# A change to a kernel

A Trainium2 kernel in Tile for eight cores. Each change is traced through the code before it is run; then its result is given, and at the end why.

## The inputs

From the reference program:

~~~python
kernel_name = 'mk_adaln_ffn_d1_seqx_r8_67c5cd'
~~~

The reference program's inputs, by name, type and shape, before any split over the cores:

~~~text
x: bfloat16 [64, 32, 512]
cond_512: bfloat16 [64, 64]
L0_cond_weights: bfloat16 [4, 32, 32, 3]
L0_cond_biases: bfloat16 [4, 32]
L0_cond_mod_w: bfloat16 [4, 32, 64]
L0_cond_mod_b: bfloat16 [4, 32]
L0_ffn_lora_A: bfloat16 [8, 16, 512]
L0_ffn_lora_B: bfloat16 [8, 512, 16]
L0_ffn_W: bfloat16 [512, 512]
L0_ffn_bias: bfloat16 [512]
L0_ffn_lora_weights: bfloat16 [8]
~~~

## The kernel

This version passes the check below.

~~~python
import numpy as np
import ml_dtypes
from concourse import mybir
from concourse.libnrt import (TRN2_NUM_CORES_PER_NODE, PhysicalAddress,
                              get_dma_mask_from_physical, logical_to_physical_core_id)
BF = mybir.dt.bfloat16
F32 = mybir.dt.float32
NODE = TRN2_NUM_CORES_PER_NODE
ALU = mybir.AluOpType
ACTF = mybir.ActivationFunctionType
EPS = 1e-8 * 288.0
BLUR = (0.125, 0.375, 0.375, 0.125)
def input_shard_spec():
    sh = ("core_a", "core_b", "hbm")
    return {"x": (sh, None, None), "cond_512": (sh, None)}
def bc(ap, axis, n):
    v = ap.unsqueeze(axis)
    shape = list(v.shape)
    shape[axis] = n
    return v.broadcast_to(shape)
def _consts():
    e32 = np.eye(32)
    ca = np.zeros((4, 32, 9, 32))
    for m in range(8):
        for k in range(3):
            if 0 <= m - k < 4:
                ca[k, :, m, :] = BLUR[m - k] * e32
    cu = np.zeros((4, 32, 5, 4, 32))
    for a in range(4):
        p, o = ((1, 0), (0, 1), (1, 1), (0, 2))[a]
        for i in range(3):
            for k in range(3):
                j = k - p - 1 + 2 * i
                if 0 <= j < 4:
                    cu[k, :, i + o, a, :] = 2 * BLUR[j] * e32
    sel = np.zeros((96, 3, 128))
    delta = np.zeros((96, 8))
    for s in range(8):
        for t in range(3):
            sel[t * 8 + s, 0, t] = 1
            sel[40 + t * 8 + s, 1, 125 + t] = 1
        sel[80 + s, 0, 3:] = 1
        sel[80 + s, 1, :125] = 1
        sel[80 + s, 2, :] = 1
    for r in range(88):
        delta[r, r % 8] = 1
    pat = np.zeros((128, 47))
    pat[:, 0:20] = 2.0
    pat[:, 0] = pat[:, 19] = 1.75
    pat[:, 22] = 2.0
    pat[:, 23:39] = 1.0
    pat[:, 41:47] = 1.0
    bfl = ml_dtypes.bfloat16
    early = ca.reshape(128, 288)[:96].astype(bfl)
    mid = np.concatenate([cu.reshape(128, 640), pat], 1)[:96].astype(bfl)
    late = np.concatenate([sel.reshape(96, 384), delta], 1).astype(bfl)
    return early, mid, late
def kernel(tc, ins, outs):
    nc = tc.nc
    x, style, out = ins["x"], ins["cond_512"], outs[0]
    cw, cbias = ins["L0_cond_weights"], ins["L0_cond_biases"]
    mw, mb = ins["L0_cond_mod_w"], ins["L0_cond_mod_b"]
    lA, lB = ins["L0_ffn_lora_A"], ins["L0_ffn_lora_B"]
    W, fbias, lw = ins["L0_ffn_W"], ins["L0_ffn_bias"], ins["L0_ffn_lora_weights"]
    np_early, np_mid, np_late = _consts()
    NE, NM, NL = np_early.shape[1], np_mid.shape[1], np_late.shape[1]
    d_early = nc.inline_tensor(np_early, name="k_early")
    d_mid = nc.inline_tensor(np_mid, name="k_mid")
    d_late = nc.inline_tensor(np_late, name="k_late")
    outr = out.rearrange("(b s) c l -> (s c) b l", s=4)
    V, SC, G, PE, SP = nc.vector, nc.scalar, nc.gpsimd, nc.tensor, nc.sync
    with tc.sbuf_pool(name="sb", bufs=1) as sb, tc.psum_pool(name="ps", bufs=1) as pp:
        ps = [pp.tile([128, 512], F32, name=f"ps{i}") for i in range(8)]
        def T(name, shape, dt=BF):
            return sb.tile(shape, dt, name=name)
        def flat(ap):
            return ap.rearrange("p a s -> p (a s)")
        wl = T("wl", [128, 32, 3])
        mwn = T("mwn", [128, 128])
        styn = T("styn", [128, 128])
        mwT = T("mwT", [65, 4, 4, 32])
        styT = T("styT", [65, 8])
        early = T("early", [96, NE])
        mid = T("mid", [96, NM])
        late = T("late", [96, NL])
        xed = T("xed", [32, 8, 14])
        xst = T("xst", [96, 8, 518])
        wn = T("wn", [128, 4, 512])
        an = T("an", [128, 512])
        bn = T("bn", [128, 8, 4, 16])
        lwc = T("lwc", [128, 1])
        bcol = T("bcol", [32, 4])
        xn = T("xn", [128, 2, 512])
        mine = T("mine", [128, 2, 512])
        identt = T("identt", [128, 128])
        onesq = T("onesq", [128, 128])
        ident = identt[:]
        i32 = identt[0:32, 0:32]
        ca = early[0:96, :]
        cu = mid[0:96, 0:640].rearrange("p (b m) -> p b m", b=5)
        pat1, pat2 = mid[0:32, 640:663], mid[0:32, 663:687]
        epsc = T("epsc", [128, 2], F32)
        r2 = T("r2", [128, 8, 32])
        r0 = T("r0", [128, 7, 32])
        r1 = T("r1", [128, 10, 32])
        xe = T("xe", [128, 16, 8])
        y0 = T("y0", [128, 16, 8])
        zt = T("zt", [128, 24, 8])
        wq = T("wq", [128, 2, 16, 8])
        lmask = T("lmask", [128, 2], F32)
        wt = T("wt", [96, 128])
        wtsq = T("wtsq", [96, 4, 4, 32])
        s32 = T("s32", [128, 4, 8], F32)
        s2 = T("s2", [128, 4, 8])
        sq = T("sq", [128, 4, 8], F32)
        d2 = T("d2", [128, 8], F32)
        g3 = T("g3", [128, 8], F32)
        g2 = T("g2", [128, 8], F32)
        g1 = T("g1", [128, 8], F32)
        sq10 = T("sq10", [128, 8], F32)
        E = T("E", [96, 2, 3, 4, 32])
        As = T("As", [128, 2, 4, 32])
        Ap = T("Ap", [128, 2, 2, 4, 32])
        Bp = T("Bp", [128, 2, 2, 4, 32])
        Dp = T("Dp", [128, 2, 2, 4, 32])
        fw = T("fw", [128, 480])
        fu = T("fu", [128, 288])
        bf32 = T("bf32", [32, 4], F32)
        bq = T("bq", [128, 4, 8])
        sb1 = T("sb1", [32, 8], F32)
        be1 = T("be1", [32, 23, 8], F32)
        bq2 = T("bq2", [128, 24, 8])
        b3p = T("b3p", [128, 12, 8])
        tmp2 = T("tmp2", [32, 23, 8], F32)
        S = T("S", [96, 8, 32])
        fb = T("fb", [128, 512])
        xnb = T("xnb", [128, 2, 512], F32)
        yc = T("yc", [128, 2, 4, 128], F32)
        lw2 = T("lw2", [128, 1], F32)
        FT = T("FT", [128, 4, 512])
        bo = T("bo", [128, 4, 128])
        bT = T("bT", [128, 512])
        q3c = T("q3c", [128, 2], F32)
        d3c = T("d3c", [128, 2], F32)
        yT = T("yT", [128, 2, 4, 128])
        wz = T("wz", [128, 128])
        pw, pq = ps[0], ps[1]
        ch = [ps[2], ps[3]]
        xr = x.rearrange("s c l -> c s l")
        Wr = W.rearrange("(b o) l -> o b l", o=128)
        def rr(t, b, n=4):
            return flat(t[:, b:b + n, :])
        def sc4(g, h, m):
            return bc(bc(g[:, 4 * h:4 * h + 4], 1, m), 3, 32)
        def msv(P, m):
            return P.rearrange("p (m s o) -> p m s o", m=m, s=4)
        def warm(n):
            for _ in range(n):
                PE.matmul(out=ps[7][:, 0:128], lhsT=wz[:], rhs=wz[:], start=True, stop=True)
        def ld_xst(h):
            for j in range(3):
                SP.dma_start(out=xst[32 * j:32 * j + 32, 4 * h:4 * h + 4, 4 - j:516 - j], in_=xr[:, 4 * h:4 * h + 4, :])
        def loads():
            V.memset(wz[:], 0.0)
            V.memset(styn[:], 0.0)
            V.memset(mwn[:, 64:128], 0.0)
            V.memset(onesq[:], 1.0)
            V.memset(epsc[:], EPS)
            V.memset(styT[:], 1.0)
            V.memset(xst[:, :, 0:4], 0.0)
            V.memset(xst[:, :, 514:518], 0.0)
            SP.dma_start(out=mwn[:, 0:64], in_=mw.rearrange("l c d -> (l c) d"))
            SP.dma_start(out=flat(wl[:]), in_=cw.rearrange("l o c k -> (l o) (c k)"))
            SP.dma_start(out=styn[0:8, 0:64], in_=style[:, :])
            SP.dma_start(out=mwT[64:65], in_=bc(mb[:, :].unsqueeze(0), 2, 4))
            SP.dma_start(out=early[:], in_=d_early[:, :])
            SP.dma_start(out=mid[:], in_=d_mid[:, :])
            SP.dma_start(out=bn[:].rearrange("p n q r -> p n (q r)"), in_=lB.rearrange("n (p q) r -> p n (q r)", q=4))
            SP.dma_start(out=wn[:, :, 0:256], in_=Wr[:, :, 0:256])
            SP.dma_start(out=lwc[:], in_=bc(lw[:], 1, 16), allow_slow_non_contiguous=True)
            SP.dma_start(out=an[:], in_=lA.rearrange("n r l -> (n r) l"))
            SP.dma_start(out=wn[:, :, 256:512], in_=Wr[:, :, 256:512])
            ld_xst(0)
            SP.dma_start(out=late[:], in_=d_late[:, :])
            ld_xst(1)
            SP.dma_start(out=fb[:], in_=fbias[:].partition_broadcast(128))
            for b in range(2):
                SP.dma_start(out=xn[:, b], in_=x[4 * b:4 * b + 4].rearrange("s c l -> (s c) l"))
        def early_consts():
            SC.activation(epsc[:, 1:2], epsc[:, 0:1], ACTF.Sqrt)
            G.affine_select(out=identt[:], in_=onesq[:], pattern=[[-1, 128]], compare_op=ALU.is_equal, fill=0.0,
                            base=0, channel_multiplier=1)
            V.memset(r2[:], 0.0)
            V.memset(r0[:], 0.0)
            V.memset(r1[:], 0.0)
            G.dma_start(out=bcol[:], in_=cbias.rearrange("l c -> c l"), allow_slow_non_contiguous=True)
            G.dma_start(out=xed[:, :, 0:7], in_=xr[:, :, 0:7], allow_slow_non_contiguous=True)
            G.dma_start(out=xed[:, :, 7:14], in_=xr[:, :, 505:512], allow_slow_non_contiguous=True)
            for t in (fw, fu, bq, bq2, b3p):
                V.memset(t[:], 0.0)
            V.memset(xe[:], 0.0)
            V.memset(y0[:], 0.0)
            V.memset(zt[:], 0.0)
            V.memset(wq[:], 0.0)
            V.memset(lmask[:, 0:1], 1.0)
            V.memset(lmask[0:3, 0:1], 0.0)
            V.memset(lmask[:, 1:2], 0.0)
            V.memset(lmask[0:125, 1:2], 1.0)
        def style_a():
            for i, P, eng in ((0, ps[1], V.tensor_copy), (1, ps[3], SC.copy)):
                PE.matmul(out=P[:, 0:64], lhsT=mwn[:], rhs=ident[:, 64 * i:64 * i + 64], start=True, stop=True)
                eng(mwT[0:64, 2 * i:2 * i + 2], bc(P[0:64, 0:64].rearrange("p (l c) -> p l c", l=2), 2, 4))
        def style_b():
            PE.matmul(out=ps[2][:, 0:8], lhsT=styn[:], rhs=ident[:, 0:8], start=True, stop=True)
            V.tensor_copy(styT[0:64, :], ps[2][0:64, 0:8])
        def wtrans():
            for k in range(3):
                PE.matmul(out=pw[32 * k:32 * k + 32, 0:128], lhsT=wl[:, :, k], rhs=ident, start=True, stop=True)
            V.tensor_copy(wt[:], pw[0:96, 0:128])
        def wsq():
            wv = bc(wt[:].rearrange("p (l c) -> p l c", l=4), 2, 4)
            V.tensor_tensor(wtsq[:], wv, wv, ALU.mult)
        def r2copy(lo, hi):
            for a in range(lo, hi):
                SC.copy(r2[32 * a:32 * a + 32, a:a + 3, :], wl[64:96].rearrange("p c k -> p k c"))
        def r0copy():
            for a in range(4):
                G.tensor_copy(r0[32 * a:32 * a + 32, a + 1:a + 4, :], wl[0:32].rearrange("p c k -> p k c"))
        def style_s():
            for l in range(4):
                PE.matmul(out=ps[6][:, 160 + 8 * l:168 + 8 * l], lhsT=mwT[:, l].rearrange("p r c -> p (r c)"), rhs=styT[:],
                          start=True, stop=True)
            SC.activation(flat(s2[:]), ps[6][:, 160:192], ACTF.Square)
            SC.copy(flat(s32[:]), ps[6][:, 160:192])
        def demod():
            for l in range(4):
                PE.matmul(out=pq[:, 192 + 8 * l:200 + 8 * l], lhsT=wtsq[:, l].rearrange("p r c -> p (r c)"),
                          rhs=s2[0:96, l, :], start=True, stop=True)
        def sqr():
            SC.activation(flat(sq[:]), pq[:, 192:224], ACTF.Sqrt, bias=epsc[:, 0:1])
        def g21():
            G.tensor_tensor(g2[:], s32[:, 2], s32[:, 1], ALU.mult)
        def sq10mul():
            G.tensor_tensor(sq10[:], sq[:, 1], sq[:, 0], ALU.mult)
        def amat():
            for m in range(2):
                PE.matmul(out=pw[:, 128 + 32 * m:160 + 32 * m], lhsT=ca[:, 128 * m:128 * m + 128],
                          rhs=wt[:, 96:128], start=True, stop=True)
        def r1mat():
            for b in range(5):
                PE.matmul(out=ps[5][:, 32 * b:32 * b + 32], lhsT=cu[:, b, :], rhs=wt[:, 32:64], start=True, stop=True)
        def r1c():
            SC.copy(r1[:, 2:7, :], ps[5][:, 0:160].rearrange("p (b o) -> p b o", b=5))
        def fwl():
            for k in range(3):
                PE.matmul(out=ps[4][0:32, 192 + 64 * k:256 + 64 * k], lhsT=wl[:, :, k],
                          rhs=ident.rearrange("p (l z) -> p l z", l=2)[:, :, 0:32], start=True, stop=True)
        def fwmat():
            for m in range(6):
                PE.matmul(out=ps[4][:, 32 * m:32 * m + 32], lhsT=ca[:, 32 * m:32 * m + 128], rhs=wt[:, 96:128],
                          start=True, stop=True)
        def fwc():
            SC.copy(fw[0:32, 0:384], ps[4][0:32, 0:384])
        def w02(l, k):
            c = 192 + 64 * k + 32 * (l == 2)
            return fw[:, c:c + 128]
        U = {(1, 0): 0, (1, 1): 32, (0, 0): 64, (1, 2): 96, (0, 1): 128, (0, 2): 160}
        def uf(p, i):
            return fu[:, U[p, i]:U[p, i] + 128]
        def fumat():
            c = 320
            for b in range(4):
                lo, hi = (32 if b == 3 else 0), (32 if b == 0 else 64)
                PE.matmul(out=ps[5][:, c:c + hi - lo], lhsT=rr(r1, b + 2), rhs=ident[:, lo:hi], start=True, stop=True)
                c += hi - lo
        def fuc():
            SC.copy(fu[0:32, 0:192], ps[5][0:32, 320:512])
        pa = pw[:, 128:192].rearrange("p (m o) -> p m o", m=2)
        def asmul(h):
            V.tensor_tensor(As[:], bc(pa, 2, 4), sc4(s32[:, 3], h, 2), ALU.mult)
        def apmul(h):
            if h == 0:
                V.tensor_tensor(Ap[:, 0], As[:], sc4(d2, 0, 2), ALU.mult)
            else:
                V.tensor_tensor(Ap[:, h], bc(pa, 2, 4), sc4(g3, h, 2), ALU.mult)
        def g3mul():
            V.tensor_tensor(g3[:], s32[:, 3], d2[:], ALU.mult)
        def d2r():
            V.reciprocal(d2[:], sq[:, 2])
        def g1r():
            V.reciprocal(g1[:], sq10[:])
        def d3r():
            V.reciprocal(d3c[:], q3c[:])
        def bmm(h):
            P, a0, a1 = ch[h], flat(Ap[:, h, 0]), flat(Ap[:, h, 1])
            PE.matmul(out=P[:, 0:128], lhsT=rr(r2, 0), rhs=a0, start=True, stop=True)
            PE.matmul(out=P[:, 128:256], lhsT=rr(r2, 4), rhs=a0, start=True, stop=False)
            PE.matmul(out=P[:, 128:256], lhsT=rr(r2, 0), rhs=a1, start=False, stop=True)
        def bmul(h):
            V.tensor_tensor(Bp[:, h], msv(ch[h][:, 0:256], 2), sc4(g2, h, 2), ALU.mult)
        def dmm(h):
            P, b0, b1 = ch[h], flat(Bp[:, h, 0]), flat(Bp[:, h, 1])
            PE.matmul(out=P[:, 0:128], lhsT=rr(r1, 2), rhs=b0, start=True, stop=False)
            PE.matmul(out=P[:, 0:128], lhsT=rr(r1, 0), rhs=b1, start=False, stop=True)
            PE.matmul(out=P[:, 128:256], lhsT=rr(r1, 6), rhs=b0, start=True, stop=False)
            PE.matmul(out=P[:, 128:256], lhsT=rr(r1, 4), rhs=b1, start=False, stop=True)
        def dmul(h):
            V.tensor_tensor(Dp[:, h], msv(ch[h][:, 0:256], 2), sc4(g1, h, 2), ALU.mult)
        def emm(h):
            P, d0, d1 = ch[h], flat(Dp[:, h, 0]), flat(Dp[:, h, 1])
            PE.matmul(out=P[0:96, 0:128], lhsT=rr(r0, 1, 3), rhs=d0, start=True, stop=True)
            PE.matmul(out=P[0:96, 128:256], lhsT=rr(r0, 4, 3), rhs=d0, start=True, stop=False)
            PE.matmul(out=P[0:96, 128:256], lhsT=rr(r0, 0, 3), rhs=d1, start=False, stop=True)
            PE.matmul(out=P[0:96, 256:384], lhsT=rr(r0, 3, 3), rhs=d1, start=True, stop=True)
        def emul(h):
            V.tensor_tensor(E[:, h], msv(ch[h][0:96, 0:384], 3), sc4(s32[0:96, 0], h, 3), ALU.mult)
        pe, psS = ps[5], ps[5]
        def xemul():
            V.tensor_tensor(xe[0:32, 1:15], xed[:].rearrange("p s q -> p q s"), bc(s32[0:32, 0], 1, 14), ALU.mult)
        def bias_a():
            G.tensor_copy(bf32[:], bcol[:])
        def bqm():
            G.tensor_tensor(bq[0:32], sq[0:32], bc(bf32[:], 2, 8), ALU.mult)
        def y015():
            G.tensor_tensor(y0[0:32, 15, :], bq[0:32, 0], g1[0:32], ALU.mult)
        def sb1m():
            G.tensor_tensor(sb1[:], s32[0:32, 2], bc(bf32[:, 1], 1, 8), ALU.mult)
        def be1m():
            G.tensor_tensor(be1[:], bc(sb1[:], 1, 23), bc(pat1, 2, 8), ALU.mult)
        def bq2m():
            G.tensor_tensor(bq2[0:32], bc(bq[0:32, 2], 1, 24), bc(pat2, 2, 8), ALU.mult)
        def b3pm():
            G.tensor_copy(b3p[0:32], bc(bq[0:32, 3], 1, 12))
        def d3col():
            for q in range(4):
                G.tensor_copy(q3c[32 * q:32 * q + 32], sq[32 * q:32 * q + 32, 3].rearrange("p (h s) -> p h s", h=2)[:, :, q])
        def edge0():
            o = pe[:, 0:96]
            PE.matmul(out=o, lhsT=ident, rhs=bc(bq[:, 0], 1, 12), start=True, stop=False)
            for k in range(3):
                PE.matmul(out=o.rearrange("p (w u s) -> p w u s", w=2, s=8), lhsT=w02(0, k),
                          rhs=xe[:].rearrange("p (w u) s -> p w u s", w=2)[:, :, k:k + 6, :], start=False, stop=(k == 2))
        def e0m():
            V.tensor_tensor(y0[0:32, 1:13], pe[0:32, 0:96].rearrange("p (u s) -> p u s", s=8), bc(g1[0:32], 1, 12), ALU.mult)
        pz = pe[:, 128:128 + 184].rearrange("p (z s) -> p z s", s=8)
        def edge1():
            pz5 = pe[:, 128:128 + 160].rearrange("p (w u q s) -> p w u q s", w=2, u=5, q=2)
            for p in range(2):
                for i in range(3):
                    rhs = y0[:, 0:14].rearrange("p (w u) s -> p w u s", w=2)[:, :, i:i + 5, :]
                    PE.matmul(out=pz5[:, :, :, p, :], lhsT=uf(p, i), rhs=rhs, start=(i == 0), stop=(i == 2))
            for i in range(3):
                PE.matmul(out=pz[:, 20:23], lhsT=uf(0, i), rhs=y0[:, 13:16], start=(i == 0), stop=(i == 2))
        def e1a():
            V.tensor_tensor(tmp2[:], pz[0:32], bc(g2[0:32], 1, 23), ALU.mult)
        def e1b():
            V.tensor_tensor(zt[0:32, 1:24], tmp2[:], be1[:], ALU.add)
        def edge2():
            o = pe[:, 320:512]
            PE.matmul(out=o, lhsT=ident, rhs=flat(bq2[:]), start=True, stop=False)
            for k in range(3):
                rhs = zt[:].rearrange("p (w u) s -> p w u s", w=2)[:, :, k:k + 8, :]
                PE.matmul(out=o[:, 0:128].rearrange("p (w u s) -> p w u s", w=2, s=8), lhsT=w02(2, k), rhs=rhs, start=False, stop=False)
            for k in range(3):
                PE.matmul(out=o[:, 144:192], lhsT=w02(2, k), rhs=bc(zt[:, 23], 1, 6), start=False, stop=(k == 2))
        def e2m():
            V.tensor_tensor(wq[0:32, :, 1:13].rearrange("p q h s -> p h q s"),
                            pe[0:32, 320:512].rearrange("p (h q s) -> p h q s", q=2, s=8),
                            bc(bc(g3[0:32], 1, 2), 1, 12), ALU.mult)
        def edge3():
            PE.matmul(out=psS[0:96, 0:32], lhsT=flat(b3p[:]), rhs=ident[:, 0:32], start=True, stop=False)
            for m in range(6):
                PE.matmul(out=psS[0:96, 0:32], lhsT=flat(wq[:, m % 2, m // 2:m // 2 + 12]), rhs=fw[:, 32 * m:32 * m + 32],
                          start=False, stop=(m == 5))
        def smul():
            V.tensor_tensor(S[:], bc(psS[0:96, 0:32], 1, 8), bc(late[:, 384:392], 2, 32), ALU.mult)
        def lora_a():
            G.tensor_scalar(lw2[:], lwc[:], 2.0, None, ALU.mult)
        def bom():
            V.tensor_copy(bo[:].rearrange("p q (n r) -> p q n r", n=8), bn[:].rearrange("p n q r -> p q n r"))
        def lora():
            for q in range(4):
                PE.matmul(out=ps[1][:].rearrange("p (o q) -> p o q", q=4)[:, :, q], lhsT=bo[:, q], rhs=ident, start=True, stop=True)
        def bTm():
            SC.activation(bT[:], ps[1][:], ACTF.Copy, scale=lw2[:, 0:1])
        FB = (6, 4, 0, 6)
        def ftr(lb):
            pf = ps[FB[lb]]
            for ob in range(4):
                PE.matmul(out=pf[:, 128 * ob:128 * ob + 128], lhsT=wn[:, ob, 128 * lb:128 * lb + 128], rhs=ident,
                          start=(ob == 0), stop=False, skip_group_check=True)
        def flora(lb):
            PE.matmul(out=ps[FB[lb]][:], lhsT=an[:, 128 * lb:128 * lb + 128], rhs=bT[:], start=False, stop=True, skip_group_check=True)
        def fevac(lb, eng=None):
            (eng or SC.copy)(FT[:, lb], ps[FB[lb]][:])
        CB = ((7, 2), (3, 7))
        LB = ((1, 2), (0, 3))
        def conv(h, j):
            P = ps[CB[h][j]]
            for i in range(2):
                lb = LB[j][i]
                for s in range(4):
                    o = P[:, 128 * i + 32 * s:128 * i + 32 * s + 32]
                    for g in range(3):
                        PE.matmul(out=o, lhsT=xst[:, 4 * h + s, 128 * lb + 3 * g:128 * lb + 3 * g + 128],
                                  rhs=E[:, h, g, s, :], start=(i == 0 and s == 0 and g == 0), stop=(g == 2),
                                  skip_group_check=True)
        def sedA():
            for i in range(2):
                PE.matmul(out=ps[1][:, 256 * i:256 * i + 256], lhsT=late[:, 128 * i:128 * i + 128], rhs=flat(S[:]),
                          start=True, stop=True)
        def sedB():
            PE.matmul(out=ps[5][:, 0:256], lhsT=late[:, 256:384], rhs=flat(S[:]), start=True, stop=True)
        def two(t, h, j):
            return t[:, h, 1:3] if j == 0 else t[:, h, 0:4:3]
        def ycopy(h, j):
            P = ps[CB[h][j]]
            src = P[:, 0:256].rearrange("p (b q) -> p b q", b=2)
            if j == 0:
                SC.copy(two(yc, h, 0), src)
            elif h == 0:
                V.tensor_tensor(two(yc, h, 1), src, bc(lmask[:], 2, 128), ALU.mult)
            else:
                for i in range(2):
                    SC.activation(yc[:, h, 3 * i], P[:, 128 * i:128 * i + 128], ACTF.Copy, scale=lmask[:, i:i + 1])
        def yevac(h, j):
            if j == 0:
                add = bc(ps[5][:, 128 * h:128 * h + 128], 1, 2)
            else:
                add = ps[1][:].rearrange("p (i q) -> p i q", i=2)[:, :, 128 * h:128 * h + 128]
            V.tensor_tensor(two(yT, h, j), two(yc, h, j), add, ALU.add)
        PB = ((4, 0), (6, 5))
        def ffn(h, c):
            for lb in (1, 2, 0, 3):
                PE.matmul(out=ps[PB[h][c]][:, 0:256], lhsT=yT[:, h, lb], rhs=FT[:, lb, 256 * c:256 * c + 256],
                          start=(lb == 1), stop=(lb == 3))
        def xnadd(h):
            G.tensor_tensor(xnb[:, h], xn[:, h], fb[:], ALU.add)
        def final(h, c):
            z = slice(256 * c, 256 * c + 256)
            V.scalar_tensor_tensor(mine[:, h, z], ps[PB[h][c]][:, 0:256], d3c[:, h:h + 1], xnb[:, h, z], ALU.mult, ALU.add)
        ET = mybir.EngineType
        with tc.manual_schedule(engines={ET.PE, ET.DVE, ET.Activation, ET.Pool, ET.SP}):
            loads()
            early_consts()
            warm(16)
            style_a()
            warm(2)
            wtrans()
            fwl()
            style_b()
            wsq()
            warm(4)
            style_s()
            r2copy(0, 2)
            bias_a()
            warm(4)
            amat()
            demod()
            sqr()
            asmul(0)
            warm(7)
            g21()
            r0copy()
            r2copy(2, 4)
            d2r()
            fwmat()
            apmul(0)
            r1mat()
            bqm()
            sq10mul()
            g3mul()
            r1c()
            bom()
            bq2m()
            bmm(0)
            apmul(1)
            fwc()
            lora()
            sb1m()
            bmul(0)
            fumat()
            d3col()
            bmm(1)
            xemul()
            fuc()
            ftr(0)
            g1r()
            dmm(0)
            lora_a()
            bmul(1)
            y015()
            edge0()
            bTm()
            be1m()
            d3r()
            ftr(1)
            e0m()
            dmm(1)
            dmul(0)
            b3pm()
            edge1()
            flora(1)
            e1a()
            flora(0)
            fevac(1)
            emm(0)
            e1b()
            ftr(2)
            emul(0)
            flora(2)
            fevac(0)
            edge2()
            dmul(1)
            fevac(2)
            conv(0, 0)
            e2m()
            edge3()
            conv(0, 1)
            ycopy(0, 0)
            smul()
            xnadd(0)
            emm(1)
            ycopy(0, 1)
            ftr(3)
            emul(1)
            flora(3)
            sedB()
            sedA()
            fevac(3)
            xnadd(1)
            yevac(0, 0)
            conv(1, 1)
            yevac(0, 1)
            ffn(0, 0)
            ycopy(1, 1)
            conv(1, 0)
            final(0, 0)
            yevac(1, 1)
            ffn(0, 1)
            ycopy(1, 0)
            yevac(1, 0)
            final(0, 1)
            ffn(1, 0)
            ffn(1, 1)
            final(1, 0)
            final(1, 1)
        recvS = [T(f"recvS{k}", [128, 3, 256]) for k in range(4)]
        recvX = [T(f"recvX{k}", [128, 4, 256]) for k in range(4)]
        allr = [r[:] for r in recvS + recvX]
        with tc.collective(replica_groups=[list(range(8))], shared_outs=allr, sems=8) as cc:
            for arm in tc.SwitchCoreId([mybir.EngineType.Pool], n=NODE):
                log = arm.logical
                rank = log % 8
                flag = arm.node_id_4 & 1
                root = PhysicalAddress.from_phys(logical_to_physical_core_id(log - rank, flag, trn_type="TRN2"))
                mask = get_dma_mask_from_physical(arm.pa.phys, root.phys)
                kw = dict(pid=root.pnc, routing_id=root.rid, dma_engine_mask=mask)
                if rank:
                    for k in range(4):
                        b, c = k // 2, k % 2
                        dst = recvS[k][:, rank - 1] if rank < 4 else recvX[k][:, rank - 4]
                        cc.remote_dma(dst, mine[:, b, 256 * c:256 * c + 256], remote_sem=cc.sems[k if rank < 4 else 4 + k], **kw)
                else:
                    cc.wait_entry_barrier(synchronizes=allr)
                    def total(lo, hi):
                        return sum(bin(get_dma_mask_from_physical(
                            logical_to_physical_core_id(log + r, flag, trn_type="TRN2"), root.phys)).count("1")
                            for r in range(lo, hi))
                    for k in range(4):
                        cc.wait_inc(cc.sems[k], total(1, 4), acquire=[recvS[k][:]])
                        cc.wait_inc(cc.sems[4 + k], total(4, 8), acquire=[recvX[k][:]])
        pid = SP.partition_id()
        with tc.If(pid == 0):
            def st_own(b, c):
                SP.dma_start(out=outr[:, b, 256 * c:256 * c + 256], in_=mine[:, b, 256 * c:256 * c + 256])
            def st_s(k):
                SP.dma_start(out=outr[:, k // 2 + 2:k // 2 + 8:2, 256 * (k % 2):256 * (k % 2) + 256], in_=recvS[k][:])
            def st_x(k):
                SP.dma_start(out=outr[:, k // 2 + 8:16:2, 256 * (k % 2):256 * (k % 2) + 256], in_=recvX[k][:])
            st_own(0, 0)
            st_s(0)
            st_own(0, 1)
            st_x(0)
            st_s(1)
            st_own(1, 0)
            st_x(1)
            st_s(2)
            st_own(1, 1)
            st_x(2)
            st_s(3)
            st_x(3)
~~~

## The check

Each version is built for the chip and then run in the instruction-level simulator with its race detector on. The run must end, and the outputs must be finite and agree with the reference within bounds. A version can fail by a data race, a semaphore race, a deadlock, NaN or inf, wrong values, a read of memory that it has not written, or a refusal by the build. The simulator fills memory that was never written with NaN and refuses most reads of bytes that still belong to an earlier tile. Tile gives a tile its slot at its first write; tiles of one tag take their slots in the order in which the code first writes them, while other ready work may be reordered; a deadlock over slots is found when the kernel is built.

## Change 1, to the kernel above

~~~diff
--- before.py
+++ after.py
@@ -12,7 +12,8 @@
 BLUR = (0.125, 0.375, 0.375, 0.125)
 def input_shard_spec():
     sh = ("core_a", "core_b", "hbm")
-    return {"x": (sh, None, None), "cond_512": (sh, None)}
+    return {"x": (sh, None, None), "cond_512": (sh, None),
+            "L0_ffn_W": (sh, None), "L0_ffn_lora_B": (None, sh, None)}
 def bc(ap, axis, n):
     v = ap.unsqueeze(axis)
     shape = list(v.shape)
@@ -83,9 +84,9 @@
         early = T("early", [96, NE])
         mid = T("mid", [96, NM])
         late = T("late", [96, NL])
-        xed = T("xed", [32, 8, 14])
+        xed = T("xed", [32, 8, 2, 7])
         xst = T("xst", [96, 8, 518])
-        wn = T("wn", [128, 4, 512])
+        wn = T("wn", [128, 512])
         an = T("an", [128, 512])
         bn = T("bn", [128, 8, 4, 16])
         lwc = T("lwc", [128, 1])
@@ -125,21 +126,19 @@
         Dp = T("Dp", [128, 2, 2, 4, 32])
         fw = T("fw", [128, 480])
         fu = T("fu", [128, 288])
-        bf32 = T("bf32", [32, 4], F32)
         bq = T("bq", [128, 4, 8])
         sb1 = T("sb1", [32, 8], F32)
-        be1 = T("be1", [32, 23, 8], F32)
         bq2 = T("bq2", [128, 24, 8])
         b3p = T("b3p", [128, 12, 8])
-        tmp2 = T("tmp2", [32, 23, 8], F32)
         S = T("S", [96, 8, 32])
         fb = T("fb", [128, 512])
         xnb = T("xnb", [128, 2, 512], F32)
         yc = T("yc", [128, 2, 4, 128], F32)
         lw2 = T("lw2", [128, 1], F32)
-        FT = T("FT", [128, 4, 512])
+        FT = T("FT", [128, 8, 4, 64])
+        ftl = T("ftl", [128, 4, 64])
         bo = T("bo", [128, 4, 128])
-        bT = T("bT", [128, 512])
+        bT = T("bT", [128, 64])
         q3c = T("q3c", [128, 2], F32)
         d3c = T("d3c", [128, 2], F32)
         yT = T("yT", [128, 2, 4, 128])
@@ -147,7 +146,6 @@
         pw, pq = ps[0], ps[1]
         ch = [ps[2], ps[3]]
         xr = x.rearrange("s c l -> c s l")
-        Wr = W.rearrange("(b o) l -> o b l", o=128)
         def rr(t, b, n=4):
             return flat(t[:, b:b + n, :])
         def sc4(g, h, m):
@@ -166,6 +164,8 @@
             V.memset(mwn[:, 64:128], 0.0)
             V.memset(onesq[:], 1.0)
             V.memset(epsc[:], EPS)
+            V.memset(wn[64:128], 0.0)
+            V.memset(bn[:], 0.0)
             V.memset(styT[:], 1.0)
             V.memset(xst[:, :, 0:4], 0.0)
             V.memset(xst[:, :, 514:518], 0.0)
@@ -175,17 +175,15 @@
             SP.dma_start(out=mwT[64:65], in_=bc(mb[:, :].unsqueeze(0), 2, 4))
             SP.dma_start(out=early[:], in_=d_early[:, :])
             SP.dma_start(out=mid[:], in_=d_mid[:, :])
-            SP.dma_start(out=bn[:].rearrange("p n q r -> p n (q r)"), in_=lB.rearrange("n (p q) r -> p n (q r)", q=4))
-            SP.dma_start(out=wn[:, :, 0:256], in_=Wr[:, :, 0:256])
-            SP.dma_start(out=lwc[:], in_=bc(lw[:], 1, 16), allow_slow_non_contiguous=True)
+            SP.dma_start(out=wn[0:64], in_=W[:, :])
+            SP.dma_start(out=bn[0:16].rearrange("p n q r -> p n (q r)"), in_=lB.rearrange("n (p q) r -> p n (q r)", q=4))
             SP.dma_start(out=an[:], in_=lA.rearrange("n r l -> (n r) l"))
-            SP.dma_start(out=wn[:, :, 256:512], in_=Wr[:, :, 256:512])
+            SP.dma_start(out=fb[:], in_=fbias[:].partition_broadcast(128))
+            SP.dma_start(out=xn[:, 0], in_=x[0:4].rearrange("s c l -> (s c) l"))
             ld_xst(0)
             SP.dma_start(out=late[:], in_=d_late[:, :])
+            SP.dma_start(out=xn[:, 1], in_=x[4:8].rearrange("s c l -> (s c) l"))
             ld_xst(1)
-            SP.dma_start(out=fb[:], in_=fbias[:].partition_broadcast(128))
-            for b in range(2):
-                SP.dma_start(out=xn[:, b], in_=x[4 * b:4 * b + 4].rearrange("s c l -> (s c) l"))
         def early_consts():
             SC.activation(epsc[:, 1:2], epsc[:, 0:1], ACTF.Sqrt)
             G.affine_select(out=identt[:], in_=onesq[:], pattern=[[-1, 128]], compare_op=ALU.is_equal, fill=0.0,
@@ -193,9 +191,10 @@
             V.memset(r2[:], 0.0)
             V.memset(r0[:], 0.0)
             V.memset(r1[:], 0.0)
+            G.dma_start(out=xed[:, :, 0], in_=xr[:, :, 0:7], allow_slow_non_contiguous=True)
+            G.dma_start(out=xed[:, :, 1], in_=xr[:, :, 505:512], allow_slow_non_contiguous=True)
             G.dma_start(out=bcol[:], in_=cbias.rearrange("l c -> c l"), allow_slow_non_contiguous=True)
-            G.dma_start(out=xed[:, :, 0:7], in_=xr[:, :, 0:7], allow_slow_non_contiguous=True)
-            G.dma_start(out=xed[:, :, 7:14], in_=xr[:, :, 505:512], allow_slow_non_contiguous=True)
+            G.dma_start(out=lwc[:], in_=bc(lw[:], 1, 16), allow_slow_non_contiguous=True)
             for t in (fw, fu, bq, bq2, b3p):
                 V.memset(t[:], 0.0)
             V.memset(xe[:], 0.0)
@@ -252,15 +251,16 @@
         def r1c():
             SC.copy(r1[:, 2:7, :], ps[5][:, 0:160].rearrange("p (b o) -> p b o", b=5))
         def fwl():
-            for k in range(3):
-                PE.matmul(out=ps[4][0:32, 192 + 64 * k:256 + 64 * k], lhsT=wl[:, :, k],
-                          rhs=ident.rearrange("p (l z) -> p l z", l=2)[:, :, 0:32], start=True, stop=True)
+            for j in range(2):
+                for k in range(3):
+                    PE.matmul(out=ps[4][32 * j:32 * j + 32, 192 + 64 * k:256 + 64 * k], lhsT=wl[:, :, k],
+                              rhs=ident.rearrange("p (l z) -> p l z", l=2)[:, :, 0:32], start=True, stop=True)
         def fwmat():
             for m in range(6):
                 PE.matmul(out=ps[4][:, 32 * m:32 * m + 32], lhsT=ca[:, 32 * m:32 * m + 128], rhs=wt[:, 96:128],
                           start=True, stop=True)
         def fwc():
-            SC.copy(fw[0:32, 0:384], ps[4][0:32, 0:384])
+            SC.copy(fw[0:64, 0:384], ps[4][0:64, 0:384])
         def w02(l, k):
             c = 192 + 64 * k + 32 * (l == 2)
             return fw[:, c:c + 128]
@@ -316,17 +316,15 @@
             V.tensor_tensor(E[:, h], msv(ch[h][0:96, 0:384], 3), sc4(s32[0:96, 0], h, 3), ALU.mult)
         pe, psS = ps[5], ps[5]
         def xemul():
-            V.tensor_tensor(xe[0:32, 1:15], xed[:].rearrange("p s q -> p q s"), bc(s32[0:32, 0], 1, 14), ALU.mult)
-        def bias_a():
-            G.tensor_copy(bf32[:], bcol[:])
+            V.tensor_tensor(xe[0:32, 1:15], xed[:].rearrange("p s w q -> p (w q) s"), bc(s32[0:32, 0], 1, 14), ALU.mult)
         def bqm():
-            G.tensor_tensor(bq[0:32], sq[0:32], bc(bf32[:], 2, 8), ALU.mult)
+            G.tensor_tensor(bq[0:32], sq[0:32], bc(bcol[:], 2, 8), ALU.mult)
         def y015():
             G.tensor_tensor(y0[0:32, 15, :], bq[0:32, 0], g1[0:32], ALU.mult)
         def sb1m():
-            G.tensor_tensor(sb1[:], s32[0:32, 2], bc(bf32[:, 1], 1, 8), ALU.mult)
+            G.tensor_tensor(sb1[:], s32[0:32, 2], bc(bcol[:, 1], 1, 8), ALU.mult)
         def be1m():
-            G.tensor_tensor(be1[:], bc(sb1[:], 1, 23), bc(pat1, 2, 8), ALU.mult)
+            G.tensor_tensor(zt[32:64, 1:24], bc(sb1[:], 1, 23), bc(pat1, 2, 8), ALU.mult)
         def bq2m():
             G.tensor_tensor(bq2[0:32], bc(bq[0:32, 2], 1, 24), bc(pat2, 2, 8), ALU.mult)
         def b3pm():
@@ -352,11 +350,9 @@
             for i in range(3):
                 PE.matmul(out=pz[:, 20:23], lhsT=uf(0, i), rhs=y0[:, 13:16], start=(i == 0), stop=(i == 2))
         def e1a():
-            V.tensor_tensor(tmp2[:], pz[0:32], bc(g2[0:32], 1, 23), ALU.mult)
-        def e1b():
-            V.tensor_tensor(zt[0:32, 1:24], tmp2[:], be1[:], ALU.add)
+            V.tensor_tensor(zt[0:32, 1:24], pz[0:32], bc(g2[0:32], 1, 23), ALU.mult)
         def edge2():
-            o = pe[:, 320:512]
+            o = ps[1][:, 320:512]
             PE.matmul(out=o, lhsT=ident, rhs=flat(bq2[:]), start=True, stop=False)
             for k in range(3):
                 rhs = zt[:].rearrange("p (w u) s -> p w u s", w=2)[:, :, k:k + 8, :]
@@ -365,7 +361,7 @@
                 PE.matmul(out=o[:, 144:192], lhsT=w02(2, k), rhs=bc(zt[:, 23], 1, 6), start=False, stop=(k == 2))
         def e2m():
             V.tensor_tensor(wq[0:32, :, 1:13].rearrange("p q h s -> p h q s"),
-                            pe[0:32, 320:512].rearrange("p (h q s) -> p h q s", q=2, s=8),
+                            ps[1][0:32, 320:512].rearrange("p (h q s) -> p h q s", q=2, s=8),
                             bc(bc(g3[0:32], 1, 2), 1, 12), ALU.mult)
         def edge3():
             PE.matmul(out=psS[0:96, 0:32], lhsT=flat(b3p[:]), rhs=ident[:, 0:32], start=True, stop=False)
@@ -380,19 +376,24 @@
             V.tensor_copy(bo[:].rearrange("p q (n r) -> p q n r", n=8), bn[:].rearrange("p n q r -> p q n r"))
         def lora():
             for q in range(4):
-                PE.matmul(out=ps[1][:].rearrange("p (o q) -> p o q", q=4)[:, :, q], lhsT=bo[:, q], rhs=ident, start=True, stop=True)
+                PE.matmul(out=ps[1][:, 0:64].rearrange("p (o q) -> p o q", q=4)[:, :, q], lhsT=bo[:, q],
+                          rhs=ident[:, 0:16], start=True, stop=True)
         def bTm():
-            SC.activation(bT[:], ps[1][:], ACTF.Copy, scale=lw2[:, 0:1])
-        FB = (6, 4, 0, 6)
-        def ftr(lb):
-            pf = ps[FB[lb]]
-            for ob in range(4):
-                PE.matmul(out=pf[:, 128 * ob:128 * ob + 128], lhsT=wn[:, ob, 128 * lb:128 * lb + 128], rhs=ident,
-                          start=(ob == 0), stop=False, skip_group_check=True)
-        def flora(lb):
-            PE.matmul(out=ps[FB[lb]][:], lhsT=an[:, 128 * lb:128 * lb + 128], rhs=bT[:], start=False, stop=True, skip_group_check=True)
-        def fevac(lb, eng=None):
-            (eng or SC.copy)(FT[:, lb], ps[FB[lb]][:])
+            SC.activation(bT[:], ps[1][:, 0:64], ACTF.Copy, scale=lw2[:, 0:1])
+        def ftr():
+            for lb in range(4):
+                PE.matmul(out=ps[6][:, 64 * lb:64 * lb + 64], lhsT=wn[:, 128 * lb:128 * lb + 128], rhs=ident[:, 0:64],
+                          start=(lb == 0), stop=False, skip_group_check=True)
+        def flora():
+            for lb in range(4):
+                PE.matmul(out=ps[6][:, 64 * lb:64 * lb + 64], lhsT=an[:, 128 * lb:128 * lb + 128], rhs=bT[:],
+                          start=False, stop=(lb == 3), skip_group_check=True)
+        def fevac():
+            SC.copy(ftl[:].rearrange("p b o -> p (b o)"), ps[6][:, 0:256])
+        def fsend():
+            cc.remote_dma_broadcast_einops(FT[:].rearrange("p r b o -> p r (b o)"), ftl[:].rearrange("p b o -> p (b o)"),
+                                           remote_sem=cc.sems[8], repeat="R p f -> S p R f")
+            cc.wait_inc(cc.sems[8], 16, acquire=[FT[:]])
         CB = ((7, 2), (3, 7))
         LB = ((1, 2), (0, 3))
         def conv(h, j):
@@ -429,126 +430,115 @@
             else:
                 add = ps[1][:].rearrange("p (i q) -> p i q", i=2)[:, :, 128 * h:128 * h + 128]
             V.tensor_tensor(two(yT, h, j), two(yc, h, j), add, ALU.add)
-        PB = ((4, 0), (6, 5))
+        PB = ((4, 6), (0, 5))
         def ffn(h, c):
             for lb in (1, 2, 0, 3):
-                PE.matmul(out=ps[PB[h][c]][:, 0:256], lhsT=yT[:, h, lb], rhs=FT[:, lb, 256 * c:256 * c + 256],
+                PE.matmul(out=ps[PB[h][c]][:, 0:256], lhsT=yT[:, h, lb], rhs=FT[:, 4 * c:4 * c + 4, lb, :],
                           start=(lb == 1), stop=(lb == 3))
-        def xnadd(h):
-            G.tensor_tensor(xnb[:, h], xn[:, h], fb[:], ALU.add)
+        def xnadd(h, c):
+            z = slice(256 * c, 256 * c + 256)
+            G.tensor_tensor(xnb[:, h, z], xn[:, h, z], fb[:, z], ALU.add)
         def final(h, c):
             z = slice(256 * c, 256 * c + 256)
             V.scalar_tensor_tensor(mine[:, h, z], ps[PB[h][c]][:, 0:256], d3c[:, h:h + 1], xnb[:, h, z], ALU.mult, ALU.add)
-        ET = mybir.EngineType
-        with tc.manual_schedule(engines={ET.PE, ET.DVE, ET.Activation, ET.Pool, ET.SP}):
-            loads()
-            early_consts()
-            warm(16)
-            style_a()
-            warm(2)
-            wtrans()
-            fwl()
-            style_b()
-            wsq()
-            warm(4)
-            style_s()
-            r2copy(0, 2)
-            bias_a()
-            warm(4)
-            amat()
-            demod()
-            sqr()
-            asmul(0)
-            warm(7)
-            g21()
-            r0copy()
-            r2copy(2, 4)
-            d2r()
-            fwmat()
-            apmul(0)
-            r1mat()
-            bqm()
-            sq10mul()
-            g3mul()
-            r1c()
-            bom()
-            bq2m()
-            bmm(0)
-            apmul(1)
-            fwc()
-            lora()
-            sb1m()
-            bmul(0)
-            fumat()
-            d3col()
-            bmm(1)
-            xemul()
-            fuc()
-            ftr(0)
-            g1r()
-            dmm(0)
-            lora_a()
-            bmul(1)
-            y015()
-            edge0()
-            bTm()
-            be1m()
-            d3r()
-            ftr(1)
-            e0m()
-            dmm(1)
-            dmul(0)
-            b3pm()
-            edge1()
-            flora(1)
-            e1a()
-            flora(0)
-            fevac(1)
-            emm(0)
-            e1b()
-            ftr(2)
-            emul(0)
-            flora(2)
-            fevac(0)
-            edge2()
-            dmul(1)
-            fevac(2)
-            conv(0, 0)
-            e2m()
-            edge3()
-            conv(0, 1)
-            ycopy(0, 0)
-            smul()
-            xnadd(0)
-            emm(1)
-            ycopy(0, 1)
-            ftr(3)
-            emul(1)
-            flora(3)
-            sedB()
-            sedA()
-            fevac(3)
-            xnadd(1)
-            yevac(0, 0)
-            conv(1, 1)
-            yevac(0, 1)
-            ffn(0, 0)
-            ycopy(1, 1)
-            conv(1, 0)
-            final(0, 0)
-            yevac(1, 1)
-            ffn(0, 1)
-            ycopy(1, 0)
-            yevac(1, 0)
-            final(0, 1)
-            ffn(1, 0)
-            ffn(1, 1)
-            final(1, 0)
-            final(1, 1)
         recvS = [T(f"recvS{k}", [128, 3, 256]) for k in range(4)]
         recvX = [T(f"recvX{k}", [128, 4, 256]) for k in range(4)]
         allr = [r[:] for r in recvS + recvX]
-        with tc.collective(replica_groups=[list(range(8))], shared_outs=allr, sems=8) as cc:
+        with tc.collective(replica_groups=[list(range(8))], shared_outs=allr + [FT[:]], sems=9) as cc:
+            ET = mybir.EngineType
+            with tc.manual_schedule(engines={ET.PE, ET.DVE, ET.Activation, ET.Pool, ET.SP}):
+                loads()
+                early_consts()
+                warm(16)
+                style_a()
+                warm(2)
+                wtrans()
+                fwl()
+                style_b()
+                wsq()
+                warm(4)
+                style_s()
+                r2copy(0, 2)
+                warm(4)
+                amat()
+                demod()
+                sqr()
+                asmul(0)
+                warm(7)
+                g21()
+                r0copy()
+                r2copy(2, 4)
+                d2r()
+                xemul()
+                r1mat()
+                apmul(0)
+                fwmat()
+                sq10mul()
+                r1c()
+                sb1m()
+                g3mul()
+                bom()
+                bqm()
+                bmm(0)
+                fwc()
+                lora_a()
+                apmul(1)
+                fumat()
+                b3pm()
+                lora()
+                g1r()
+                d3col()
+                fuc()
+                bmul(0)
+                bmm(1)
+                bTm()
+                edge0()
+                y015()
+                bmul(1)
+                dmm(0)
+                bq2m()
+                d3r()
+                e0m()
+                dmm(1)
+                be1m()
+                dmul(0)
+                edge1()
+                dmul(1)
+                emm(0)
+                xnadd(0, 0)
+                e1a()
+                emm(1)
+                emul(0)
+                edge2()
+                xnadd(0, 1)
+                conv(0, 0)
+                e2m()
+                emul(1)
+                edge3()
+                conv(0, 1)
+                ycopy(0, 0)
+                xnadd(1, 1)
+                smul()
+                sedB()
+                xnadd(1, 0)
+                sedA()
+                ycopy(0, 1)
+                yevac(0, 0)
+                conv(1, 1)
+                yevac(0, 1)
+                ffn(0, 0)
+                ycopy(1, 1)
+                conv(1, 0)
+                final(0, 0)
+                yevac(1, 1)
+                ffn(0, 1)
+                ycopy(1, 0)
+                yevac(1, 0)
+                final(0, 1)
+                ffn(1, 0)
+                ffn(1, 1)
+                final(1, 0)
+                final(1, 1)
             for arm in tc.SwitchCoreId([mybir.EngineType.Pool], n=NODE):
                 log = arm.logical
                 rank = log % 8
~~~

### Trace

1. Hunks, in order.
   - `input_shard_spec` shards `L0_ffn_W` on axis 0 and `L0_ffn_lora_B` on axis 1.
   - Tiles: `xed` becomes [32,8,2,7] and `wn` [128,512]. `bf32`, `be1` and `tmp2` go. `FT` becomes [128,8,4,64], `ftl` [128,4,64] is new, and `bT` becomes [128,64]. `Wr` goes.
   - `loads`: memsets of `wn[64:128]` and `bn`; DMAs of 64 rows of W and 16 partitions of `bn`; the order of `fb` and `xn` changes.
   - `early_consts`: `xed` is loaded in two halves, and `lwc` moves to the Pool queue.
   - `fwl` and `fwc`: rows 32:64 of `ps[4]` and `fw` are filled too.
   - `xemul`, `bqm`, `sb1m`: new view of `xed`, and `bcol` read directly. `be1m` writes `zt[32:64]`, and `e1a` writes `zt[0:32]`.
   - `edge2` and `e2m` move to `ps[1][:, 320:512]`.
   - `lora` and `bTm` shrink to 64 columns. `ftr`, `flora` and `fevac` take no argument and use `ps[6][:, 0:256]`. `fsend` is new, on `cc.sems[8]`.
   - `PB` becomes `((4, 6), (0, 5))`, `ffn` reads `FT[:, 4 * c:4 * c + 4, lb, :]`, and `xnadd` works on halves.
   - The collective opens before the schedule with `FT[:]` among its outputs and `sems=9`. The call list is rewritten.

2. Shard shapes. With eight shards, W gives 64 rows, which match `wn[0:64]`. The lora B view has 64/4 = 16 partitions by 8 by 64 elements, which matches `bn[0:16]`. `V.memset(wn[64:128], 0.0)` and `V.memset(bn[:], 0.0)` cover what no DMA fills. Memset and DMA overlap only on `bn[0:16]`, and that same-tile pair is a write-after-write that Tile tracks. These shapes agree.

3. `xed`: is the flattened index still the same? `p s w q -> p (w q) s` yields 14 positions, with w=0 from columns 0:7 and w=1 from columns 505:512. Both halves are written by the two Pool DMAs. The target `xe[0:32, 1:15]` also has 14 positions, so this closes.

4. The bias fold. Previously `zt[0:32] = tmp2 + be1`. Now rows 0:32 hold the product and rows 32:64 hold be1. For the matmul to add them, `fw` rows 32:64 must repeat rows 0:32 in columns 192:384. `fwl` at j=0 writes rows 0:32 and at j=1 rows 32:64, with the same operands, and `fwc` copies `fw[0:64, 0:384]`. Columns 0:192 of rows 32:64 carry another block of `fwmat`, but in `edge3` the other operand's rows 32:64 are `wq`, zero from its memset, and `e2m` writes only `wq[0:32]`. `edge0` likewise meets zero rows of `xe`. The sum is preserved.

5. `edge2` in bank 1. Earlier users of `ps[1]` are `style_a`, `demod` (192:224) and `lora` (0:64). `sqr` reads the demod columns and `bTm` the lora columns, both listed before `edge2`. The `start=True` of `edge2` clears the written-bits of that bank, which the Trainium skill's PSUM page says leaves the data in place. `e2m` is listed before `sedA`, which overwrites all 512 columns, and Tile orders accesses to a tile. No overlap remains.

6. Order of moved small operations. `bqm` comes before `b3pm`, `y015` and `bq2m`. `g3mul` follows `d2r` and precedes `apmul(1)`. `sq10mul` precedes `g1r`, `g1r` precedes `y015` and `e0m`, `d3col` precedes `d3r`, and `sb1m` precedes `be1m`, which precedes `edge2`. `lora_a` and `lora` precede `bTm`. All four `xnadd` halves precede their `final`. Every operand here has its writer earlier.

7. `PB` banks. `ffn(0,0)` uses `ps[4]`, last read by `fwc`. `ffn(0,1)` uses `ps[6]`, last read by `style_s`. `ffn(1,0)` uses `ps[0]`, last read for `pa` by `apmul(1)`. `ffn(1,1)` uses `ps[5]`, read by `yevac(1,0)`, which precedes it. The first matmul of each group has lb=1 and `start=True`. Nothing collides.

8. Who writes `FT`? The only lines naming it as a destination are in `fsend`: `cc.remote_dma_broadcast_einops(FT[:]..., ftl[:]..., remote_sem=cc.sems[8], ...)`, followed by `cc.wait_inc(cc.sems[8], 16, acquire=[FT[:]])`. `ftl` is written only in `fevac`, from `ps[6]`, which `ftr` and `flora` fill. Each of these is a `def`, so it acts only if called.

9. The printed call list, walked for those names: after `bom()` and `bqm()` come `bmm(0)`, `fwc()`, `lora_a()`, `apmul(1)`, `fumat()`, `b3pm()`, `lora()`. After `bTm()` come `edge0()`, `y015()`, `bmul(1)`. The tail runs from `dmul(1)` through `emm(0)`, the xnadd halves, `conv`, `sedB`, `sedA` and `yevac(0, 0)` to `ffn(0, 0)`. The old list had `ftr(0)` to `ftr(3)`, four `flora` and four `fevac`. The new list has no `ftr()`, `flora()`, `fevac()` or `fsend()`. The arms after the schedule send only `mine`. The list is printed without a gap, so these calls are absent.

10. The consequence at the first reader. `ffn(0, 0)` has c=0 and lb=1 first, so its rhs is `FT[:, 0:4, 1, :]`, 256 columns on 128 partitions. No DMA, memset or engine instruction on any core has written those bytes, and no remote core sends them, since every core runs the same code. The listing of `FT[:]` in `shared_outs` only declares the tile; no printed line fills it. `ffn(1, 1)` would read blocks 4:8, equally unwritten.

11. Does another fault come earlier? `cc.sems[8]` is neither incremented nor waited on, so it cannot hang. `bT`, `wn` and `an` are written and never used, which is harmless. `be1m` on Pool reads partitions 0:32 and writes `zt[32:64]`, both in SBUF. `bcol` is bf16 where `bf32` was fp32, holding the same values. The receive counts for `recvS` and `recvX` keep semaphores 0 to 7. None of these fails before `ffn`.

12. Weighing. The missing producer of `FT` is certain on every schedule. It shows as a read of memory never written, either when Tile finds no write behind the read or when the simulator reaches the matmul. A NaN carried on to `mine` would be the later symptom of the same fault, and a refusal by the builder over the unwritten tile is a smaller possibility. The forecast is a failure by an unwritten read of `FT` in `ffn(0, 0)`.

Verdict before the run: it reads memory that it has not written, or goes out of bounds (chance of passing: 2 in 100).

### Result

The version read memory that it had not written, or went out of bounds.

~~~text
concourse.bass_interp.WorkerFailure: Worker process crashed during simulation: 1 (exit code 1), 2 (exit code 1), 3 (exit code 1), 4 (exit code 1), 5 (exit code 1), 6 (exit code 1), 7 (exit code 1), 8 (exit code 1)
Worker 1 raised RuntimeError: Attempt to read data for sbuf tensor FT_162 (id: 60) accessed memory that's uninitialized
(The other workers' errors are in this exception's `raised`, and on stderr.)
~~~

## Trying a fix

Steps 9 and 10 found this: worker 1's message names FT_162 as the uninitialized tensor, the tile that ffn(0, 0) reads. The schedule must call ftr(), flora(), fevac() and fsend(), after bTm() supplies bT and before ffn(0, 1) reuses ps[6].

~~~diff
--- before.py
+++ after.py
@@ -493,4 +493,8 @@
                 bmm(1)
                 bTm()
+                ftr()
+                flora()
+                fevac()
+                fsend()
                 edge0()
                 y015()
~~~

The four calls fill ftl and push it into the eight rank slots of every core's FT, and each sender adds 2, matching the count of 16 that guards the reads in ffn. All their inputs have earlier writers, and style_s has finished with ps[6] by then. The remaining risk is the new send's entry barrier beside the later explicit one, or a second fault that the missing FT hid. A pass is likely. Chance of passing: 83 in 100.

The patched version passed the check.

The pass confirms that the four calls supply `FT` with what `ffn` reads, and that neither the extra send beside the explicit entry barrier nor a hidden second fault fails the check; the patched version was not run on a chip. The patch cures the fault and keeps the sharding and the gather. The four calls stand in one block between `bTm()` and `edge0()`, but not all of them must follow `bTm()`: `ftr()` could be listed earlier, since it needs no `bT`. Nor is `ffn(0, 1)` the tightest limit at the other end: all four must be listed before `ffn(0, 0)`, the first reader of `FT`.

## Why change 1 failed

The deciding rule is that a tile needs a producer that is executed before it is read; a `def` that nobody calls and a listing in `shared_outs` are none. It comes from the code and the message. In the kernel before the change, `fevac(0)` to `fevac(3)` wrote all four `FT[:, lb]` blocks.

A chip would be harmed too (not run): by the code, the matmuls would multiply by whatever bytes lie in `FT`, and the outputs would not depend on `W`.

The trace in hindsight. The forecast was right. Step 9 decided it, with steps 8 and 10 supplying the sole writer and the first reader. The result settles the doubt left in step 12: the build did not refuse the unwritten tile, and the simulator stopped at the read itself, before any NaN could spread. Step 11 named no second fault, and the pass of the patched version showed none.

To carry over. When a change turns per-block helpers into argument-free ones, adds a send helper and rewrites the call list, check that each `def` which writes what a reader takes from a tile is called before that reader; a declaration in `shared_outs` does not fill the tile.
